# A change to a kernel

A Trainium2 kernel in raw Bass. Each change is traced through the code before it is run; then its result is given, and at the end why.

## The inputs

From the reference program:

~~~python
kernel_name = 'mk_flamingo_gated_d1_seqx_r4_c4e83a'
~~~

The reference program's inputs, by name, type and shape:

~~~text
x: float32 [8, 512, 256]
ctx_1024: float32 [8, 512, 256]
g_xattn: float32 [1]
g_ffn: float32 [1]
L0_xattn_Wq: float32 [256, 256]
L0_xattn_Wk: float32 [256, 256]
L0_xattn_Wv: float32 [256, 256]
L0_xattn_Wo: float32 [256, 256]
L0_ffn_Wg: float32 [256, 8]
L0_ffn_bg: float32 [8]
L0_ffn_W1: float32 [8, 256, 256]
L0_ffn_b1: float32 [8, 256]
L0_ffn_W2: float32 [8, 256, 256]
L0_ffn_b2: float32 [8, 256]
~~~

## The kernel

This version passes the check below. Parts that the changes do not touch are left out, as marked.

~~~python
from contextlib import ExitStack
import concourse.bass as bass
from concourse import mybir
ALU = mybir.AluOpType
ACT = mybir.ActivationFunctionType
AX = mybir.AxisListType
F32 = mybir.dt.float32
BF16 = mybir.dt.bfloat16
I32 = mybir.dt.int32
U32 = mybir.dt.uint32
P = 128
D = 256
KC = D // P
H = 16
EPS = 1e-5
GB = 4
T8 = 8
T_DVE = 4
# ... lines 19 to 26 stand in the diff
    if isinstance(value, int) and value <= 0:
        return
    eng.wait_ge(sem, value)
def wait_apart(eng, sem, value, passed):
    if isinstance(value, int) and value <= 0:
# ... lines 32 to 34 left out
class Steps:
    def __init__(self, eng, sem, call, per_call):
        self.eng, self.sem, self.base, self.per, self.at = eng, sem, call * per_call, per_call, 0
    def then(self, ins, passed=None):
        ins.then_inc(self.sem, 1)
        self.at += 1
        assert self.at <= self.per
        if passed is None:
            self.eng.wait_ge(self.sem, self.base + self.at)
        else:
            wait_apart(self.eng, self.sem, self.base + self.at, passed)
def flamingo_block(nc, x, ctx_t, g_x, g_f, w_qkvo, wg, bg, w1b, w2, b2, consts, out):
    tokens = x.shape[0]
    tiles = tokens // P
    pairs = tiles // 2
    region = tokens + P
    blocks = tiles + E
    x_v = x.rearrange("(p j) d -> p j d", p=P)
    rows = nc.dram_tensor("routed_rows", (E * region + P, ROW), F32).ap()
    with ExitStack() as stack:
        def sb(name, shape, dt=F32):
            return stack.enter_context(nc.sbuf_tensor("sb_" + name, shape, dt))
        def ps(name, shape):
            return stack.enter_context(nc.psum_tensor("ps_" + name, shape, F32))
        def sem(name):
            return stack.enter_context(nc.semaphore(name))
        cst = sb("cst", [P, C_BLK + blocks])
        wt = sb("wt", [P, 4, KC, D])
        wg_sb = sb("wg", [P, KC, E])
        bg_sb = sb("bg", [P, E])
        w2_sb = sb("w2", [P, E, KC, D])
        b2_sb = sb("b2", [P, E, D])
        gates = sb("gates", [P, 2])
        tg = sb("tg", [P, 2])
        tri = sb("tri", [P, P], BF16)
        ones = sb("ones", [P, P], BF16)
        neg_half = sb("neg_half", [P, 2])
        x_sb = sb("x", [P, tiles, D])
        ct = sb("ct", [P, KC, 2, P])
# ... lines 74 to 77 left out
        xn = sb("xn", [P, 2, D])
        xt = sb("xt", [P, KC, 2, P])
        y_q = sb("y_q", [P, 32, H])
        y_k = sb("y_k", [P, 32, H])
# ... lines 82 to 87 stand in the diff
        pe_x = sb("pe_x", [P, 2, 512])
        sm = sb("sm", [P, 2, 32])
        rs = sb("rs", [P, 2, 32])
        rt = sb("rt", [P, 2, 32])
        at = sb("at", [P, 2, GB, 4, H])
        om = sb("om", [P, 2, H, 32])
        cn = sb("cn", [P, 2, H, H])
        ot = sb("ot", [P, KC, 2, P])
        xs = sb("xs", [P, 2, ROW])
        st1 = sb("st1", [P, 2, 6])
        ve1 = sb("ve1", [P, 2])
        x1n = sb("x1n", [P, 2, D])
        x1t = sb("x1t", [P, KC, 2, P])
        lg = sb("lg", [P, 2, E])
# ... lines 102 to 106 left out
        base = sb("base", [P, E])
        rb = sb("rb", [P, 2, E])
        tot = sb("tot", [P, 2, E])
# ... lines 110 to 116 stand in the diff
        cmm = sb("cmm", [P, E, E])
        cum = sb("cum", [P, 2, E])
        org = sb("org", [P, E])
# ... lines 120 to 126 stand in the diff
        ht = [sb(f"ht_{i}", [P, KC, P]) for i in range(2)]
        yo = [sb(f"yo_{i}", [P, D]) for i in range(2)]
        yf = [sb(f"yf_{i}", [P, D]) for i in range(2)]
        tok_i = [sb(f"tok_i_{i}", [P, 1], U32) for i in range(2)]
        tr = [ps(f"tr{i}", [P, 512]) for i in range(2)]
        pr = [ps(f"pr{i}", [P, 512]) for i in range(2)]
# ... lines 133 to 135 left out
        x_in, ct_in = sem("x_in"), sem("ct_in")
        setup_step, consts_ok, zero_ok = sem("setup_step"), sem("consts_ok"), sem("zero_ok")
        tanh_ok = sem("tanh_ok")
        passed_dve, passed_pool = sem("passed_dve"), sem("passed_pool")
        ln_step, ln_var, ln_pow, ln_done = sem("ln_step"), sem("ln_var"), sem("ln_pow"), sem("ln_done")
        xt_done, xt_out = sem("xt_done"), sem("xt_out")
# ... lines 142 to 148 stand in the diff
        at_done, at_out = sem("at_done"), sem("at_out")
        sum_step, rt_done = sem("sum_step"), sem("rt_done")
        av_done = sem("av_done")
        om_done = sem("om_done")
        cn_done, ot_done, ot_out, wo_done = sem("cn_done"), sem("ot_done"), sem("ot_out"), sem("wo_done")
        res_step, res_var, res_pow, res_done = sem("res_step"), sem("res_var"), sem("res_pow"), sem("res_done")
        x1t_done, x1t_out, lg_done = sem("x1t_done"), sem("x1t_out"), sem("lg_done")
        pick_step, oh_done, rank_done = sem("pick_step"), sem("oh_done"), sem("rank_done")
        pos_step, rank_read, pos_done = sem("pos_step"), sem("rank_read"), sem("pos_done")
        routed = sem("routed")
# ... lines 159 to 165 stand in the diff
        stored = [sem(f"stored{i}") for i in range(2)]
        ident = cst[:, C_ID:C_ID + P]
        block = stack.enter_context(nc.Block())
        def slots(eng, pre, slot):
            pre()
            slot(0)
            slot(1)
            with eng.Fori(2, pairs - 1) as k:
                slot(k)
            slot(pairs - 1)
            slot(pairs)
            slot(pairs + 1)
        def has(k, shift):
            return not isinstance(k, int) or 0 <= k + shift < pairs
        def block_slots(eng, slot, skew):
            for b in range(4):
                slot(b, b, 0)
            with eng.Fori(1, blocks // 4 - 1) as turn:
                for q in range(4):
                    slot(4 * turn + q, q, turn)
            for b in range(blocks - 4, blocks + skew):
                slot(b, b % 4, b // 4)
        @block.sync
        def _(sp):
            def pre():
                sp.dma_start(cst[:], consts).then_inc(cst_in, 16)
                sp.dma_start(x_sb[:, 0:2, :], x_v[:, 0:2, :]).then_inc(x_in, 16)
                sp.dma_start(ct[:].rearrange("p a b c -> p (a b c)"), ctx_t[0]).then_inc(ct_in, 16)
                sp.dma_start(wt[:], w_qkvo).then_inc(wt_in, 16)
                sp.dma_start(gates[:, 0:1], g_x.partition_broadcast(P)).then_inc(gate_in, 16)
                sp.dma_start(gates[:, 1:2], g_f.partition_broadcast(P)).then_inc(gate_in, 16)
                sp.dma_start(wg_sb[:], wg).then_inc(gate_in, 16)
                sp.dma_start(bg_sb[:], bg.partition_broadcast(P)).then_inc(gate_in, 16)
            def load(n):
                sp.wait_ge(x_in, 16 * n)
                sp.dma_start(x_sb[:, bass.ds(2 * n, 2), :], x_v[:, bass.ds(2 * n, 2), :]).then_inc(x_in, 16)
                sp.wait_ge(v_done, n)
                sp.dma_start(ct[:].rearrange("p a b c -> p (a b c)"),
# ... lines 204 to 225 stand in the diff
        @block.tensor
# ... lines 227 to 233 stand in the diff
                        last = pe.transpose(tr[0][:, q:q + P], xn[:, s, kc * P:(kc + 1) * P], ident)
                last.then_inc(xt_done, 1)
            def project(src, w, bank, done):
                for s in range(2):
                    for kc in range(KC):
# ... lines 239 to 274 stand in the diff
                wait(pe, sub_done, 2 * n)
                if isinstance(n, int) and n == 0:
                    pe.wait_ge(zero_ok, 1)
                for s in range(2):
                    for g in range(GB):
                        for c in range(4):
                            i = (g * 4 + c) * 2 + s
                            q = s * 512 + g * P
                            last = pe.matmul(s_ps[32 * c:32 * c + H, q:q + P], lhsT=qt[:, i, :],
                                             rhs=kb[:, i, :, :].rearrange("p t j -> p (t j)"),
# ... lines 285 to 300 stand in the diff
                pe.wait_ge(vb_done, n + 1)
                wait(pe, om_done, 2 * n)
                for s in range(2):
                    pe.wait_ge(at_out, 2 * n + s + 1)
                    for g in range(GB):
                        for c in range(4):
                            i = (g * 4 + c) * 2 + s
                            q = s * 512 + g * P
                            last = pe.matmul(o_ps[32 * c:32 * c + H, q:q + P], lhsT=at[:, s, g, c, :],
                                             rhs=vb[:, i, :, :].rearrange("p t h -> p (t h)"),
                                             start=True, stop=True)
                    last.then_inc(av_done, 1)
            def transpose_o(n):
                pe.wait_ge(cn_done, n + 1)
                wait(pe, x1t_out, n)
                for kc in range(KC):
                    for s in range(2):
                        q = (kc * 2 + s) * P
                        last = pe.transpose(tr[1][:, q:q + P],
                                            cn[:, s, 8 * kc:8 * kc + 8, :].rearrange("p h i -> p (h i)"), ident)
                last.then_inc(ot_done, 1)
# ... lines 322 to 335 stand in the diff
                        last = pe.transpose(tr[1][:, q:q + P], x1n[:, s, kc * P:(kc + 1) * P], ident)
                last.then_inc(x1t_done, 1)
# ... lines 338 to 355 stand in the diff
                    scores(k)
                if has(k, -2):
# ... lines 358 to 393 stand in the diff
            def transpose_b(b, i):
                pe.wait_ge(xbn_done, b + 1)
                wait(pe, xbt_out, b - 1)
# ... lines 397 to 410 stand in the diff
                ex = pe.value_load(tab[0:1, 1, bass.ds(b, 1)], min_val=0, max_val=E - 1)
                pe.wait_ge(gelu_done, b + 1)
                wait(pe, yb_done, b - 1)
                for ic in range(KC):
                    last = pe.matmul(o_ps[:, 512 * i:512 * i + D], lhsT=ht[i][:, ic, :],
                                     rhs=w2_sb[:, bass.ds(ex, 1), ic, :].rearrange("p a d -> p (a d)"),
                                     start=(ic == 0), stop=(ic == KC - 1))
                last.then_inc(y_done, 1)
            pe.wait_ge(late_in, 32)
            pe.wait_ge(tab_done, 1)
            transpose_b(0, 0)
            def expert_slot(b, q, turn):
# ... lines 423 to 429 stand in the diff
                    layer2(b - 1, 1 - i)
            block_slots(pe, expert_slot, 1)
        @block.scalar
        def _(act):
            def copy_xt(n):
                act.wait_ge(xt_done, n + 1)
                wait(act, q_done, n)
                act.copy(xt[:].rearrange("p a b c -> p (a b c)"), tr[0][:]).then_inc(xt_out, 1)
            def copy_qt(n):
                act.wait_ge(qt_done, n + 1)
                wait(act, score_done, 2 * n)
                act.copy(qt[:].rearrange("p a b -> p (a b)"), tr[0][:]).then_inc(qt_out, 1)
# ... lines 442 to 460 stand in the diff
            def copy_at(n, s):
# ... lines 462 to 468 stand in the diff
                act.copy(ot[:].rearrange("p a b c -> p (a b c)"), tr[1][:]).then_inc(ot_out, 1)
            def copy_x1t(n):
                act.wait_ge(x1t_done, n + 1)
                wait(act, lg_done, n)
                act.copy(x1t[:].rearrange("p a b c -> p (a b c)"), tr[1][:]).then_inc(x1t_out, 1)
# ... lines 474 to 506 stand in the diff
                known = isinstance(b, int)
                if not known or b < blocks:
                    act.wait_ge(h_done, b + 1)
# ... lines 510 to 516 stand in the diff
            def copy_xbt(b, i):
                act.wait_ge(xbt_done, b + 1)
                wait(act, h_done, b - 1)
                act.copy(xbt[i][:].rearrange("p a b -> p (a b)"), tr[i][:, 0:KC * P]).then_inc(xbt_out, 1)
# ... lines 521 to 523 left out
        def _(dve):
            def norm_x(n):
                step = Steps(dve, ln_step, n, 3)
                dve.wait_ge(x_in, 16 * (n + 1))
                for s in range(2):
                    last = dve.bn_stats(st[:, s, :], x_sb[:, bass.ds(2 * n + s, 1), :].rearrange("p a d -> p (a d)"))
                step.then(last, passed_dve)
                for s in range(2):
                    last = dve.bn_aggr(mv[:, s, :], st[:, s, :])
                step.then(last)
                dve.tensor_scalar(ve[:], mv[:, :, 1], EPS, None, ALU.add).then_inc(ln_var, 1)
                dve.wait_ge(ln_pow, n + 1)
                wait(dve, xt_done, n)
                for s in range(2):
                    last = dve.tensor_scalar(xn[:, s, :], x_sb[:, bass.ds(2 * n + s, 1), :].rearrange("p a d -> p (a d)"),
                                             mv[:, s, 0:1], rstd[:, s:s + 1], ALU.subtract, ALU.mult)
                last.then_inc(ln_done, 1)
                step.then(dve.memset(st[:, 0, 0:1], 0.0))
            def turn_qk(n, done, done_t, y, bank, out_sem):
                dve.wait_ge(done, n + 1)
                wait(dve, done_t, n)
                dve.transpose(y[:].rearrange("p t h -> p h t"),
                              pr[bank][:].rearrange("p (s h i) -> p h s i", s=2, h=H)).then_inc(out_sem, 1)
            def turn_v(n):
                dve.wait_ge(v_done, n + 1)
                wait(dve, vt_done, n)
                dve.transpose(y_v[:].rearrange("p t j -> p j t"),
                              pr[0][:].rearrange("p (s h j) -> p j s h", s=2, h=H)).then_inc(yv_out, 1)
            def spread_k(n):
                dve.wait_ge(kt_out, n + 1)
                wait(dve, score_done, 2 * n)
                for t in range(T_DVE):
                    last = dve.tensor_scalar(kb[:, :, t, :], kt[:], cst[:, C_MASK + t:C_MASK + t + 1], None, ALU.mult)
                last.then_inc(kb_done, 1)
            def shift(n, s):
                dve.wait_ge(score_done, 2 * n + s + 1)
                sv = s_ps[:, 512 * s:512 * (s + 1)].rearrange("p (t j) -> p t j", j=H)
# ... lines 561 to 563 left out
                dve.tensor_tensor(pe_x[:, s, :].rearrange("p (t j) -> p t j", j=H), sv,
                                  mx[:, s, :].unsqueeze(2).broadcast_to([P, 32, H]), ALU.subtract).then_inc(sub_done, 1)
            def sums(n):
                step = Steps(dve, sum_step, n, 2)
                dve.wait_ge(exp_done, 2 * n + 2)
                step.then(dve.tensor_reduce(sm[:], pe_x[:].rearrange("p s (t j) -> p s t j", j=H), AX.X, ALU.add))
                step.then(dve.reciprocal(rs[:], sm[:]))
                wait(dve, cn_done, n)
                dve.transpose(rt[:].rearrange("p s t -> p (s t)"), rs[:].rearrange("p s t -> p (s t)")).then_inc(rt_done, 1)
            def turn_o(n):
                wait(dve, cn_done, n)
                for s in range(2):
                    dve.wait_ge(av_done, 2 * n + s + 1)
                    dve.transpose(om[:, s], o_ps[:, 512 * s:512 * (s + 1)].rearrange("p (t h) -> p h t", h=H)).then_inc(om_done, 1)
            def residual(n):
# ... lines 579 to 585 stand in the diff
                step.then(last, passed_dve)
                for s in range(2):
                    last = dve.bn_aggr(xs[:, s, D:D + 2], st1[:, s, :])
                step.then(last)
                dve.tensor_scalar(ve1[:], xs[:, :, D + 1], EPS, None, ALU.add).then_inc(res_var, 1)
                dve.tensor_copy(xs[:, :, D + 2], cst[:, bass.ds(C_TOK + 2 * n, 2)])
                dve.wait_ge(res_pow, n + 1)
                wait(dve, x1t_done, n)
                for s in range(2):
                    last = dve.tensor_scalar(x1n[:, s, :], xs[:, s, 0:D], xs[:, s, D:D + 1], xs[:, s, D + 1:D + 2],
                                             ALU.subtract, ALU.mult)
                last.then_inc(res_done, 1)
            def wide(ap):
                return ap.unsqueeze(1).broadcast_to([P, 2, E])
            def deep(ap):
                return ap.unsqueeze(2).broadcast_to([P, 2, E])
# ... lines 602 to 608 stand in the diff
                step.then(dve.tensor_reduce(lw[:], le[:], AX.X, ALU.max))
                wait(dve, rank_done, n)
                dve.tensor_tensor(oh[:], le[:], deep(lw[:]), ALU.is_equal)
                dve.tensor_tensor(oh_b[:], le[:], deep(lw[:]), ALU.is_equal).then_inc(oh_done, 1)
# ... lines 613 to 620 stand in the diff
                step.then(dve.tensor_reduce(pos[:], rb[:], AX.X, ALU.add))
                dve.tensor_copy(pos_i[:], pos[:]).then_inc(pos_done, 1)
                step.then(dve.tensor_tensor(base[:], base[:], tot[:, 0, :], ALU.add))
# ... lines 624 to 648 stand in the diff
                step = Steps(dve, setup_step, 0, 2)
                dve.memset(neg_half[:], -0.5)
                dve.memset(xs[:], 0.0)
                dve.memset(ones[:], 1.0)
                dve.memset(pad_row[:], 0.0)
                dve.memset(s_ps[:], 0.0)
                step.then(dve.memset(o_ps[:], 0.0))
                dve.memset(pad_row[:, D + 2:D + 3], 2.0 * tokens)
                dve.wait_ge(cst_in, 16)
                dve.tensor_copy(tri[:], cst[:, C_TRI:C_TRI + P])
                step.then(dve.tensor_copy(base[:], cst[:, C_BASE:C_BASE + E]))
# ... lines 660 to 684 stand in the diff
            step.then(dve.tensor_tensor(cmm[:], nb[:].unsqueeze(1).broadcast_to([P, E, E]),
                                        cst[:, C_TRI8:C_TRI8 + 64].rearrange("p (a b) -> p a b", a=E), ALU.mult))
            step.then(dve.tensor_reduce(cum[:, 0, :], cmm[:], AX.X, ALU.add))
            step.then(dve.tensor_tensor(cum[:, 1, :], cum[:, 0, :], nb[:], ALU.subtract))
            step.then(dve.scalar_tensor_tensor(org[:], cum[:, 1, :], -float(P), cst[:, C_BASE:C_BASE + E], ALU.mult, ALU.add))
            bnum = cst[:, C_BLK:C_BLK + blocks]
# ... lines 691 to 693 left out
            step.then(dve.tensor_tensor(bm[:, 0], be(cum[:, 0, :]), wb, ALU.is_le))
            step.then(dve.tensor_tensor(bm[:, 1], be(cum[:, 1, :]), wb, ALU.is_le))
            step.then(dve.tensor_tensor(bm[:, 1], bm[:, 1], bm[:, 0], ALU.subtract))
            step.then(dve.tensor_tensor(bm[:, 2], bm[:, 1], be(org[:]), ALU.mult))
            step.then(dve.tensor_reduce(br[:, 0:3], bm[:], AX.X, ALU.add))
            dve.tensor_scalar(tab[:, 1, :], br[:, 0, :], float(E - 1), None, ALU.min)
            step.then(dve.tensor_scalar(br[:, 3, :], bnum, float(P), -float(E * region), ALU.mult, ALU.add))
            step.then(dve.tensor_tensor(br[:, 3, :], br[:, 3, :], br[:, 1, :], ALU.mult))
            step.then(dve.tensor_tensor(br[:, 3, :], br[:, 3, :], br[:, 2, :], ALU.add))
            step.then(dve.tensor_scalar(tab[:, 0, :], br[:, 3, :], float(E * region), None, ALU.add))
            dve.sem_inc(tab_done, 1)
            def norm_b(b, q, turn):
                i = q % 2
                dve.wait_ge(xb_in[q], 16 * (turn + 1))
# ... lines 708 to 710 left out
            def finish(b, q, nth):
                i = q % 2
                ex = dve.value_load(tab[0:1, 1, bass.ds(b, 1)], min_val=0, max_val=E - 1)
                dve.wait_ge(y_done, b + 1)
                wait(dve, stored[i], 16 * nth)
                dve.tensor_tensor(yo[i][:], o_ps[:, 512 * i:512 * i + D],
                                  b2_sb[:, bass.ds(ex, 1), :].rearrange("p a d -> p (a d)"), ALU.add).then_inc(yb_done, 1)
                dve.tensor_copy(tok_i[i][:], xb[q][:, D + 2:D + 3])
                dve.wait_ge(yb_done, b + 1)
                dve.scalar_tensor_tensor(yf[i][:], yo[i][:], tg[:, 1:2], xb[q][:, 0:D], ALU.mult, ALU.add).then_inc(yf_done, 1)
# ... lines 721 to 730 left out
        def _(pool):
            def pow_x(n):
                pool.wait_ge(ln_var, n + 1)
                pool.tensor_tensor(rstd[:], ve[:], neg_half[:], ALU.pow).then_inc(ln_pow, 1)
            def pow_x1(n):
                pool.wait_ge(res_var, n + 1)
                pool.tensor_tensor(xs[:, :, D + 1], ve1[:], neg_half[:], ALU.pow).then_inc(res_pow, 1)
            def divide(n):
# ... lines 739 to 741 left out
                for s in range(2):
                    last = pool.tensor_tensor(cn[:, s], om[:, s, :, 0:H],
                                              rt[:, s, 0:H].unsqueeze(1).broadcast_to([P, H, H]), ALU.mult)
                last.then_inc(cn_done, 1)
            def route(n):
                pool.wait_ge(pos_done, n + 1)
                wait_apart(pool, res_done, n + 1, passed_pool)
                for s in range(2):
                    pool.indirect_dma_start(rows, bass.IndirectOffsetOnAxis(ap=pos_i[:, s:s + 1], axis=0),
                                            xs[:, s, :], None).then_inc(routed, 16)
            def slot(k):
                if has(k, -1):
# ... lines 754 to 763 stand in the diff
            slot(0)
            slot(1)
            with pool.Fori(2, pairs - 2) as k:
# ... lines 767 to 777 stand in the diff
                pool.indirect_dma_start(out, bass.IndirectOffsetOnAxis(ap=tok_i[i][:, 0:1], axis=0),
                                        yf[i][:], None, bounds_check=tokens - 1, oob_is_err=False).then_inc(stored[i], 16)
            block_slots(pool, store, 0)
def kernel(x, ctx_1024, g_xattn, g_ffn, L0_xattn_Wq, L0_xattn_Wk, L0_xattn_Wv, L0_xattn_Wo, L0_ffn_Wg,
# ... lines 782 to 791 left out
    pairs = tiles // 2
    region = tokens + P
    blocks = tiles + E
    def chunked(w):
        return np.moveaxis(w.reshape(w.shape[:-2] + (KC, P, w.shape[-1])), -3, -2)
    ctx_t = a["ctx_1024"].reshape(P, pairs, 2, KC, P).transpose(1, 4, 3, 2, 0).reshape(pairs, P, KC * 2 * P)
    w_qkvo = np.stack([chunked(a[f"L0_xattn_W{n}"].T) for n in "qkvo"], axis=1)
    w1 = chunked(a["L0_ffn_W1"]).reshape(E, P, KC * D)
    b1 = a["L0_ffn_b1"].reshape(E, KC, P).transpose(0, 2, 1)
    w1b = np.concatenate([w1, b1], axis=2)
    w2 = chunked(a["L0_ffn_W2"]).transpose(1, 0, 2, 3)
    p = np.arange(P)
    consts = np.zeros((P, C_BLK + blocks), np.float32)
    consts[:, C_ID:C_ID + P] = np.eye(P)
    consts[:, C_TRI:C_TRI + P] = p[:, None] < p[None, :]
    consts[:, C_MASK:C_MASK + T8] = (p[:, None] // H) == np.arange(T8)[None, :]
# ... lines 808 to 814 stand in the diff
    ins = {
        "x_in": a["x"].reshape(tokens, D), "ctx_in": ctx_t, "gx_in": a["g_xattn"], "gf_in": a["g_ffn"],
        "wqkvo_in": w_qkvo, "wg_in": chunked(a["L0_ffn_Wg"]), "bg_in": a["L0_ffn_bg"], "w1_in_": w1b,
        "w2_in": w2, "b2_in": a["L0_ffn_b2"].reshape(-1), "consts_in": consts,
# ... lines 819 to 822 left out
    out = nc.dram_tensor("out_rows", (tokens, D), F32, kind="ExternalOutput").ap()
# ... lines 824 to 826 left out
~~~

## The check

Each version is built for the chip and then run in the instruction-level simulator with its race detector on. The run must end, and the outputs must be finite and agree with the reference within bounds. A version can fail by a data race, a semaphore race, a deadlock, NaN or inf, wrong values, a read of memory that it has not written, or a refusal by the build. The simulator fills memory that was never written with NaN and refuses most reads of bytes that still belong to an earlier tile.

## Change 1, to the kernel above

~~~diff
--- before.py
+++ after.py
@@ -19,8 +19,7 @@
 E = 8
 ROW = D + 4
 C_ID, C_TRI, C_MASK, C_REV, C_BASE, C_TRI8 = 0, P, 2 * P, 2 * P + 8, 2 * P + 16, 2 * P + 24
-C_LANE = C_TRI8 + 64
-C_TOK = C_LANE + 1
+C_TOK = C_TRI8 + 64
 C_NUM = C_TOK + 32
 C_BLK = C_NUM + 32
 def wait(eng, sem, value):
@@ -82,6 +81,7 @@
         y_v = sb("y_v", [P, 32, H])
         qt = sb("qt", [P, 32, H])
         kt = sb("kt", [P, 32, H])
+        vt = sb("vt", [P, 32, H])
         kb = sb("kb", [P, 32, T8, H])
         vb = sb("vb", [P, 32, T8, H])
         mx = sb("mx", [P, 2, 32])
@@ -110,7 +110,7 @@
         pos = sb("pos", [P, 2])
         pos_i = sb("pos_i", [P, 2], U32)
         pad_row = sb("pad_row", [P, ROW])
-        pad_i = sb("pad_i", [P, E], U32)
+        pad_i = sb("pad_i", [P, E], I32)
         cnt = sb("cnt", [P, E])
         nbm = sb("nbm", [P, E, 32])
         nb = sb("nb", [P, E])
@@ -120,7 +120,7 @@
         bm = sb("bm", [P, 3, blocks, E])
         br = sb("br", [P, 4, blocks])
         tab = sb("tab", [P, 2, blocks], I32)
-        w1_sb = [sb(f"w1_{i}", [P, KC * D + KC]) for i in range(2)]
+        w1_sb = [sb(f"w1_{i}", [P, KC * D + KC]) for i in range(4)]
         xb = [sb(f"xb_{i}", [P, ROW]) for i in range(4)]
         xbn = [sb(f"xbn_{i}", [P, D]) for i in range(2)]
         xbt = [sb(f"xbt_{i}", [P, KC, P]) for i in range(2)]
@@ -142,7 +142,7 @@
         q_done, k_done, v_done = sem("q_done"), sem("k_done"), sem("v_done")
         yq_out, yk_out, yv_out = sem("yq_out"), sem("yk_out"), sem("yv_out")
         qt_done, kt_done, vt_done = sem("qt_done"), sem("kt_done"), sem("vt_done")
-        qt_out, kt_out = sem("qt_out"), sem("kt_out")
+        qt_out, kt_out, vt_out = sem("qt_out"), sem("kt_out"), sem("vt_out")
         kb_done, vb_done = sem("kb_done"), sem("vb_done")
         score_done = sem("score_done")
         max_done, sub_done, exp_done = sem("max_done"), sem("sub_done"), sem("exp_done")
@@ -159,7 +159,7 @@
         pad_done, pad_in = sem("pad_done"), sem("pad_in")
         tab_step, tab_done = sem("tab_step"), sem("tab_done")
         xb_in = [sem(f"xb_in{i}") for i in range(4)]
-        w1_in = [sem(f"w1_in{i}") for i in range(2)]
+        w1_in = [sem(f"w1_in{i}") for i in range(4)]
         xbn_done, xbt_done, xbt_out = sem("xbn_done"), sem("xbt_done"), sem("xbt_out")
         h_done, gelu_done = sem("h_done"), sem("gelu_done")
         y_done, yb_done, yf_done = sem("y_done"), sem("yb_done"), sem("yf_done")
@@ -204,22 +204,26 @@
                              ctx_t[bass.ds(n, 1)].rearrange("a p f -> p (a f)")).then_inc(ct_in, 16)
             pre()
             load(1)
+            sp.wait_ge(consts_ok, 1)
+            sp.dma_start(rows[E * region:E * region + P, :], pad_row[:]).then_inc(pad_in, 16)
             sp.dma_start(w2_sb[:], w2).then_inc(late_in, 16)
             sp.dma_start(b2_sb[:].rearrange("p e d -> p (e d)"), b2.partition_broadcast(P)).then_inc(late_in, 16)
             with sp.Fori(2, pairs) as n:
                 load(n)
+            sp.wait_ge(pad_done, 1)
+            for e in range(E):
+                row = sp.value_load(pad_i[0:1, e:e + 1], min_val=0, max_val=E * region)
+                sp.dma_start(rows[bass.ds(row, P), :], pad_row[:]).then_inc(pad_in, 16)
             sp.wait_ge(tab_done, 1)
             sp.wait_ge(routed, 32 * pairs)
             sp.wait_ge(pad_in, 16 * (E + 1))
             def fetch(b, q, turn):
-                i = q % 2
                 row = sp.value_load(tab[0:1, 0, bass.ds(b, 1)], min_val=0, max_val=E * region)
                 ex = sp.value_load(tab[0:1, 1, bass.ds(b, 1)], min_val=0, max_val=E - 1)
                 wait(sp, yf_done, b - 3)
                 sp.dma_start(xb[q][:], rows[bass.ds(row, P), :]).then_inc(xb_in[q], 16)
-                wait(sp, h_done, b - 1)
-                wait(sp, gelu_done, b - 1)
-                sp.dma_start(w1_sb[i][:], w1b[bass.ds(ex, 1)].rearrange("a p f -> p (a f)")).then_inc(w1_in[i], 16)
+                wait(sp, gelu_done, b - 3)
+                sp.dma_start(w1_sb[q][:], w1b[bass.ds(ex, 1)].rearrange("a p f -> p (a f)")).then_inc(w1_in[q], 16)
             block_slots(sp, fetch, 0)
             for i in range(2):
                 sp.wait_ge(stored[i], 8 * blocks)
@@ -227,7 +231,7 @@
         def _(pe):
             def transpose_x(n):
                 pe.wait_ge(ln_done, n + 1)
-                wait(pe, vb_done, n)
+                wait(pe, qt_out, n)
                 for kc in range(KC):
                     for s in range(2):
                         q = (kc * 2 + s) * P
@@ -239,36 +243,38 @@
                         last = pe.matmul(pr[bank][:, s * D:(s + 1) * D], lhsT=src[:, kc, s, :],
                                          rhs=wt[:, w, kc, :], start=(kc == 0), stop=(kc == KC - 1))
                 last.then_inc(done, 1)
+            def project_k(n):
+                pe.wait_ge(ct_in, 16 * (n + 1))
+                wait(pe, yq_out, n)
+                wait(pe, oh_done, n - 2)
+                project(ct, 1, 1, k_done)
+            def project_v(n):
+                wait(pe, yv_out, n)
+                wait(pe, rank_read, n - 2)
+                project(ct, 2, 0, v_done)
             def project_q(n):
                 pe.wait_ge(xt_out, n + 1)
-                wait(pe, yv_out, n)
-                wait(pe, oh_done, n - 2)
-                project(xt, 0, 0, q_done)
-            def project_k(n):
-                pe.wait_ge(ct_in, 16 * (n + 1))
-                wait(pe, yk_out, n)
-                wait(pe, rank_read, n - 2)
-                project(ct, 1, 1, k_done)
-            def project_v(n):
-                pe.wait_ge(yq_out, n + 1)
-                project(ct, 2, 0, v_done)
+                pe.wait_ge(yk_out, n + 1)
+                project(xt, 0, 1, q_done)
             def transpose_y(y, bank, done):
                 for g in range(GB):
                     last = pe.transpose(tr[bank][:, g * P:(g + 1) * P],
                                         y[:, T8 * g:T8 * (g + 1), :].rearrange("p t h -> p (t h)"), ident)
                 last.then_inc(done, 1)
+            def transpose_k(n):
+                pe.wait_ge(yk_out, n + 1)
+                pe.wait_ge(xt_out, n + 1)
+                transpose_y(y_k, 0, kt_done)
+            def transpose_v(n):
+                pe.wait_ge(yv_out, n + 1)
+                wait(pe, vt_out, n)
+                wait(pe, ot_out, n - 1)
+                transpose_y(y_v, 1, vt_done)
             def transpose_q(n):
                 pe.wait_ge(yq_out, n + 1)
+                pe.wait_ge(kt_out, n + 1)
+                wait(pe, at_out, 2 * n - 1)
                 transpose_y(y_q, 0, qt_done)
-            def transpose_k(n):
-                pe.wait_ge(yk_out, n + 1)
-                wait(pe, at_out, 2 * n - 1)
-                transpose_y(y_k, 1, kt_done)
-            def transpose_v(n):
-                pe.wait_ge(yv_out, n + 1)
-                wait(pe, at_out, 2 * n)
-                pe.wait_ge(qt_out, n + 1)
-                transpose_y(y_v, 0, vt_done)
             def scores(n):
                 pe.wait_ge(qt_out, n + 1)
                 pe.wait_ge(kb_done, 2 * n + 2)
@@ -285,16 +291,14 @@
                                              start=True, stop=True)
                     last.then_inc(score_done, 1)
             def transpose_a(n, more):
-                for s, bank in ((0, 1), (1, 0)):
+                for s in range(2):
                     pe.wait_ge(exp_done, 2 * n + s + 1)
-                    if s == 0:
-                        pe.wait_ge(kt_out, n + 1)
-                    else:
-                        pe.wait_ge(vb_done, n + 1)
-                        if more:
-                            pe.wait_ge(qt_out, n + 2)
+                    if more:
+                        pe.wait_ge((kt_out, vt_out)[s], n + 2)
+                    elif s == 1:
+                        pe.wait_ge(ot_out, n)
                     for g in range(GB):
-                        last = pe.transpose(tr[bank][:, g * P:(g + 1) * P],
+                        last = pe.transpose(tr[s][:, g * P:(g + 1) * P],
                                             pe_x[:, s, g * P:(g + 1) * P], ident)
                     last.then_inc(at_done, 1)
             def values(n):
@@ -322,14 +326,12 @@
             def project_o(n, more):
                 pe.wait_ge(ot_out, n + 1)
                 if more:
-                    pe.wait_ge(yk_out, n + 3)
+                    pe.wait_ge(yv_out, n + 3)
                 wait(pe, rank_read, n)
-                project(ot, 3, 1, wo_done)
-            def transpose_x1(n, more):
+                project(ot, 3, 0, wo_done)
+            def transpose_x1(n, halves):
                 pe.wait_ge(res_done, n + 1)
-                if more:
-                    pe.wait_ge(kt_out, n + 3)
-                wait(pe, at_out, min(2 * n + 3, 2 * pairs) if isinstance(n, int) else 2 * n + 3)
+                pe.wait_ge(at_out, halves)
                 for kc in range(KC):
                     for s in range(2):
                         q = (kc * 2 + s) * P
@@ -338,18 +340,18 @@
             def logits(n, more):
                 pe.wait_ge(x1t_out, n + 1)
                 if more:
-                    pe.wait_ge(yv_out, n + 3)
+                    pe.wait_ge(yq_out, n + 3)
                 wait(pe, oh_done, n)
                 for s in range(2):
                     for kc in range(KC):
-                        last = pe.matmul(pr[0][:, s * E:(s + 1) * E], lhsT=x1t[:, kc, s, :],
+                        last = pe.matmul(pr[1][:, s * E:(s + 1) * E], lhsT=x1t[:, kc, s, :],
                                          rhs=wg_sb[:, kc, :], start=(kc == 0), stop=(kc == KC - 1))
                 last.then_inc(lg_done, 1)
             def ranks(n):
                 pe.wait_ge(oh_done, n + 1)
                 rhs = oh_b[:].rearrange("p s e -> p (s e)")
-                pe.matmul(pr[1][:, 0:2 * E], lhsT=tri[:], rhs=rhs, start=True, stop=True)
-                pe.matmul(pr[1][:, 2 * E:4 * E], lhsT=ones[:], rhs=rhs, start=True, stop=True).then_inc(rank_done, 1)
+                pe.matmul(pr[0][:, 0:2 * E], lhsT=tri[:], rhs=rhs, start=True, stop=True)
+                pe.matmul(pr[0][:, 2 * E:4 * E], lhsT=ones[:], rhs=rhs, start=True, stop=True).then_inc(rank_done, 1)
             def slot(k):
                 more = has(k, 1)
                 if has(k, 0):
@@ -358,36 +360,35 @@
                     ranks(k - 2)
                 if more:
                     transpose_x(k + 1)
+                    project_k(k + 1)
                 if has(k, -1):
                     transpose_o(k - 1)
                 if more:
+                    project_v(k + 1)
+                    transpose_k(k + 1)
                     project_q(k + 1)
-                    project_k(k + 1)
-                    project_v(k + 1)
+                    transpose_v(k + 1)
                 if has(k, -1):
                     project_o(k - 1, more)
+                if has(k, 0):
+                    transpose_a(k, more)
                 if more:
                     transpose_q(k + 1)
-                if has(k, 0):
-                    transpose_a(k, more)
-                if more:
-                    transpose_k(k + 1)
-                    transpose_v(k + 1)
                 if has(k, 0):
                     values(k)
                 if has(k, -1):
-                    transpose_x1(k - 1, more)
+                    transpose_x1(k - 1, 2 * k + 2 if has(k, 0) else 2 * pairs)
                     logits(k - 1, more)
             def pre():
                 pe.wait_ge(cst_in, 16)
                 transpose_x(0)
                 pe.wait_ge(wt_in, 16)
-                project_q(0)
                 project_k(0)
                 project_v(0)
+                transpose_k(0)
+                project_q(0)
+                transpose_v(0)
                 transpose_q(0)
-                transpose_k(0)
-                transpose_v(0)
                 pe.wait_ge(gate_in, 64)
                 pe.wait_ge(consts_ok, 1)
             slots(pe, pre, slot)
@@ -397,14 +398,15 @@
                 for kc in range(KC):
                     last = pe.transpose(tr[i][:, kc * P:(kc + 1) * P], xbn[i][:, kc * P:(kc + 1) * P], ident)
                 last.then_inc(xbt_done, 1)
-            def layer1(b, i, nth):
+            def layer1(b, q, turn):
+                i = q % 2
                 pe.wait_ge(xbt_out, b + 1)
-                pe.wait_ge(w1_in[i], 16 * (nth + 1))
+                pe.wait_ge(w1_in[q], 16 * (turn + 1))
                 wait(pe, gelu_done, b - 1)
                 for ic in range(KC):
                     for kc in range(KC):
                         last = pe.matmul(pr[i][:, ic * P:(ic + 1) * P],
-                                         lhsT=w1_sb[i][:, kc * D + ic * P:kc * D + (ic + 1) * P],
+                                         lhsT=w1_sb[q][:, kc * D + ic * P:kc * D + (ic + 1) * P],
                                          rhs=xbt[i][:, kc, :], start=(kc == 0), stop=(kc == KC - 1))
                 last.then_inc(h_done, 1)
             def layer2(b, i):
@@ -423,7 +425,7 @@
                 i = q % 2
                 known = isinstance(b, int)
                 if not known or b < blocks:
-                    layer1(b, i, 2 * turn + q // 2)
+                    layer1(b, q, turn)
                 if not known or b + 1 < blocks:
                     transpose_b(b + 1, 1 - i)
                 if not known or b > 0:
@@ -442,19 +444,23 @@
             def copy_kt(n):
                 act.wait_ge(kt_done, n + 1)
                 wait(act, kb_done, 2 * n)
-                act.copy(kt[:].rearrange("p a b -> p (a b)"), tr[1][:]).then_inc(kt_out, 1)
-            def spread(dst, src, mask_from, mask_to):
-                for t in range(mask_from, mask_to):
-                    last = act.activation(dst[:, :, t, :], src, ACT.Copy, scale=cst[:, C_MASK + t:C_MASK + t + 1])
+                act.copy(kt[:].rearrange("p a b -> p (a b)"), tr[0][:]).then_inc(kt_out, 1)
+            def copy_vt(n):
+                act.wait_ge(vt_done, n + 1)
+                wait(act, vb_done, n)
+                act.copy(vt[:].rearrange("p a b -> p (a b)"), tr[1][:]).then_inc(vt_out, 1)
+            def spread(dst, src, first):
+                for t in range(first, T8):
+                    last = act.activation(dst[:, :, t, :], src[:], ACT.Copy, scale=cst[:, C_MASK + t:C_MASK + t + 1])
                 return last
             def spread_k(n):
                 wait(act, score_done, 2 * n)
                 act.wait_ge(kt_out, n + 1)
-                spread(kb, kt[:], T_DVE, T8).then_inc(kb_done, 1)
+                spread(kb, kt, T_DVE).then_inc(kb_done, 1)
             def spread_v(n):
-                act.wait_ge(vt_done, n + 1)
                 wait(act, av_done, 2 * n)
-                spread(vb, tr[0][:].rearrange("p (q h) -> p q h", h=H), 0, T8).then_inc(vb_done, 1)
+                act.wait_ge(vt_out, n + 1)
+                spread(vb, vt, 0).then_inc(vb_done, 1)
             def exps(n, s):
                 act.wait_ge(sub_done, 2 * n + s + 1)
                 act.activation(pe_x[:, s, :], pe_x[:, s, :], ACT.Exp, scale=float(H) ** -0.5).then_inc(exp_done, 1)
@@ -462,7 +468,7 @@
                 act.wait_ge(at_done, 2 * n + s + 1)
                 wait(act, av_done, 2 * n)
                 act.copy(at[:, s].rearrange("p g c i -> p (g c) i"),
-                         tr[1 - s][:].rearrange("p (q w) -> p q w", w=32)[:, :, 0:H]).then_inc(at_out, 1)
+                         tr[s][:].rearrange("p (q w) -> p q w", w=32)[:, :, 0:H]).then_inc(at_out, 1)
             def copy_ot(n):
                 act.wait_ge(ot_done, n + 1)
                 wait(act, wo_done, n)
@@ -474,33 +480,34 @@
             def slot(k):
                 more = has(k, 1)
                 if has(k, 0):
+                    spread_v(k)
+                if more:
+                    copy_xt(k + 1)
+                if has(k, 0):
                     exps(k, 0)
-                if more:
-                    copy_xt(k + 1)
                 if has(k, -1):
                     copy_ot(k - 1)
                 if has(k, 0):
                     exps(k, 1)
                 if more:
-                    copy_qt(k + 1)
+                    copy_kt(k + 1)
+                    spread_k(k + 1)
+                    copy_vt(k + 1)
                 if has(k, 0):
                     copy_at(k, 0)
                     copy_at(k, 1)
                 if more:
-                    copy_kt(k + 1)
-                    spread_k(k + 1)
+                    copy_qt(k + 1)
                 if has(k, -1):
                     copy_x1t(k - 1)
-                if more:
-                    spread_v(k + 1)
             def pre():
                 act.wait_ge(gate_in, 64)
                 act.activation(tg[:], gates[:], ACT.Tanh).then_inc(tanh_ok, 1)
                 copy_xt(0)
-                copy_qt(0)
                 copy_kt(0)
                 spread_k(0)
-                spread_v(0)
+                copy_vt(0)
+                copy_qt(0)
             slots(act, pre, slot)
             def expert_slot(b, q, turn):
                 i = q % 2
@@ -510,7 +517,7 @@
                     wait(act, y_done, b - 1)
                     for ic in range(KC):
                         last = act.activation(ht[i][:, ic, :], pr[i][:, ic * P:(ic + 1) * P], ACT.Gelu,
-                                              bias=w1_sb[i][:, KC * D + ic:KC * D + ic + 1])
+                                              bias=w1_sb[q][:, KC * D + ic:KC * D + ic + 1])
                     last.then_inc(gelu_done, 1)
                 if not known or b + 1 < blocks:
                     copy_xbt(b + 1, 1 - i)
@@ -579,7 +586,7 @@
                 step = Steps(dve, res_step, n, 3)
                 dve.wait_ge(wo_done, n + 1)
                 wait(dve, routed, 32 * n)
-                step.then(dve.scalar_tensor_tensor(xs[:, :, 0:D], pr[1][:].rearrange("p (s d) -> p s d", s=2), tg[:, 0:1],
+                step.then(dve.scalar_tensor_tensor(xs[:, :, 0:D], pr[0][:].rearrange("p (s d) -> p s d", s=2), tg[:, 0:1],
                                                    x_sb[:, bass.ds(2 * n, 2), :], ALU.mult, ALU.add))
                 for s in range(2):
                     last = dve.bn_stats(st1[:, s, :], xs[:, s, 0:D])
@@ -602,7 +609,7 @@
             def pick(n):
                 step = Steps(dve, pick_step, n, 5)
                 dve.wait_ge(lg_done, n + 1)
-                step.then(dve.tensor_tensor(lg[:], pr[0][:, 0:2 * E].rearrange("p (s e) -> p s e", s=2), wide(bg_sb[:]), ALU.add))
+                step.then(dve.tensor_tensor(lg[:], pr[1][:, 0:2 * E].rearrange("p (s e) -> p s e", s=2), wide(bg_sb[:]), ALU.add))
                 step.then(dve.tensor_reduce(lm[:], lg[:], AX.X, ALU.max))
                 step.then(dve.tensor_tensor(lg[:], lg[:], deep(lm[:]), ALU.is_equal))
                 step.then(dve.tensor_tensor(le[:], lg[:], wide(cst[:, C_REV:C_REV + E]), ALU.mult))
@@ -613,8 +620,8 @@
             def place(n):
                 step = Steps(dve, pos_step, n, 6)
                 dve.wait_ge(rank_done, n + 1)
-                dve.tensor_copy(tot[:].rearrange("p s e -> p (s e)"), pr[1][:, 2 * E:4 * E])
-                step.then(dve.tensor_tensor(rb[:], pr[1][:, 0:2 * E].rearrange("p (s e) -> p s e", s=2), wide(base[:]), ALU.add))
+                dve.tensor_copy(tot[:].rearrange("p s e -> p (s e)"), pr[0][:, 2 * E:4 * E])
+                step.then(dve.tensor_tensor(rb[:], pr[0][:, 0:2 * E].rearrange("p (s e) -> p s e", s=2), wide(base[:]), ALU.add))
                 dve.sem_inc(rank_read, 1)
                 step.then(dve.tensor_tensor(rb[:, 1, :], rb[:, 1, :], tot[:, 0, :], ALU.add))
                 step.then(dve.tensor_tensor(rb[:], rb[:], oh[:], ALU.mult))
@@ -624,25 +631,26 @@
                 step.then(dve.tensor_tensor(base[:], base[:], tot[:, 1, :], ALU.add))
             def slot(k):
                 more = has(k, 1)
-                if has(k, -1):
-                    turn_o(k - 1)
                 if has(k, 0):
                     shift(k, 0)
                     shift(k, 1)
                 if has(k, -2):
                     place(k - 2)
                 if more:
-                    turn_qk(k + 1, q_done, qt_done, y_q, 0, yq_out)
                     turn_qk(k + 1, k_done, kt_done, y_k, 1, yk_out)
                     turn_v(k + 1)
+                if has(k, 2):
+                    norm_x(k + 2)
+                if more:
+                    turn_qk(k + 1, q_done, qt_done, y_q, 1, yq_out)
                 if has(k, 0):
                     sums(k)
+                if more:
+                    spread_k(k + 1)
                 if has(k, -1):
                     residual(k - 1)
-                if more:
-                    spread_k(k + 1)
-                if has(k, 2):
-                    norm_x(k + 2)
+                if has(k, 0):
+                    turn_o(k)
                 if has(k, -1):
                     pick(k - 1)
             def pre():
@@ -660,25 +668,23 @@
                 dve.sem_inc(zero_ok, 1)
                 dve.sem_inc(consts_ok, 1)
                 norm_x(0)
-                turn_qk(0, q_done, qt_done, y_q, 0, yq_out)
                 turn_qk(0, k_done, kt_done, y_k, 1, yk_out)
                 turn_v(0)
+                turn_qk(0, q_done, qt_done, y_q, 1, yq_out)
+                norm_x(1)
                 spread_k(0)
-                norm_x(1)
                 dve.wait_ge(gate_in, 64)
                 dve.wait_ge(tanh_ok, 1)
-            def slot_(k):
+            pre()
+            slot(0)
+            slot(1)
+            with dve.Fori(2, pairs - 2) as k:
                 slot(k)
-            pre()
-            slot_(0)
-            slot_(1)
-            with dve.Fori(2, pairs - 2) as k:
-                slot_(k)
             for k in range(pairs - 2, pairs + 2):
-                slot_(k)
+                slot(k)
             step = Steps(dve, tab_step, 0, 17)
             step.then(dve.tensor_tensor(cnt[:], base[:], cst[:, C_BASE:C_BASE + E], ALU.subtract))
-            dve.tensor_scalar(pad_i[:], base[:], cst[:, C_LANE:C_LANE + 1], None, ALU.add).then_inc(pad_done, 1)
+            dve.tensor_copy(pad_i[:], base[:]).then_inc(pad_done, 1)
             step.then(dve.tensor_tensor(nbm[:], cnt[:].unsqueeze(2).broadcast_to([P, E, 32]),
                                         cst[:, C_NUM:C_NUM + 32].unsqueeze(1).broadcast_to([P, E, 32]), ALU.is_gt))
             step.then(dve.tensor_reduce(nb[:], nbm[:], AX.X, ALU.add))
@@ -754,10 +760,10 @@
                     divide(k - 1)
                 if has(k, -2):
                     route(k - 2)
+                if has(k, 2):
+                    pow_x(k + 2)
                 if has(k, -1):
                     pow_x1(k - 1)
-                if has(k, 2):
-                    pow_x(k + 2)
             pool.wait_ge(consts_ok, 1)
             pow_x(0)
             pow_x(1)
@@ -767,11 +773,6 @@
                 slot(k)
             for k in range(pairs - 2, pairs + 2):
                 slot(k)
-            pool.wait_ge(pad_done, 1)
-            for e in range(E):
-                pool.indirect_dma_start(rows, bass.IndirectOffsetOnAxis(ap=pad_i[:, e:e + 1], axis=0),
-                                        pad_row[:], None).then_inc(pad_in, 16)
-            pool.dma_start(rows[E * region:E * region + P, :], pad_row[:]).then_inc(pad_in, 16)
             def store(b, q, turn):
                 i = q % 2
                 wait_apart(pool, yf_done, b + 1, passed_pool)
@@ -808,7 +809,6 @@
     consts[:, C_REV:C_REV + E] = E - np.arange(E)
     consts[:, C_BASE:C_BASE + E] = region * np.arange(E)
     consts[:, C_TRI8:C_TRI8 + E * E] = (np.arange(E)[None, :] <= np.arange(E)[:, None]).reshape(-1)
-    consts[:, C_LANE] = p
     consts[:, C_TOK:C_TOK + tiles] = tiles * p[:, None] + np.arange(tiles)[None, :]
     consts[:, C_NUM:C_NUM + 32] = P * np.arange(32)
     consts[:, C_BLK:C_BLK + blocks] = np.arange(blocks)
~~~

### Trace

1. The hunks in order.
- Constants: C_LANE goes, and C_TOK starts at C_TRI8+64.
- Buffers: `vt` is new, `pad_i` becomes I32 and `w1_sb` grows to 4. Semaphores: `vt_out` is new and `w1_in` grows to 4.
- SP: the pad writes move here, eight of them through `value_load` of `pad_i`. `fetch` indexes w1 by q.
- PE: banks and order change. tr0 carries x, k, a0, q; tr1 carries o, v, a1, x1; pr0 carries ranks, v, o; pr1 carries k, q, logits.
- Layer 1 uses w1[q].
- ACT: `copy_vt` is new, `spread_v` moves to the head of the slot, `copy_at` reads tr[s].
- DVE: the order is k, v, norm_x, q, sums, spread_k, residual, turn_o, pick, and the pr reads swap banks.
- Pool: pow_x goes before pow_x1, and the pads are removed.

2. Space: tiles is at most 32 by C_NUM, so x is 32768 B, kb and vb 16384 each, w2 16384, wt and b2 8192 each, w1 4*2056 = 8224. With the rest the printed buffers come to about 170,000 B. The Trainium skill's SBUF page gives about 208 KiB usable. The unseen lines would need some 40 KB more, which the small statistics buffers do not suggest. Closed.

3. tr0 in slot k. `transpose_x(k+1)` has `wait(pe, qt_out, n)` with n=k+1, so copy_qt(k) has left. transpose_k waits `xt_out` k+2. transpose_a s=0 waits `kt_out` n+2 = k+2. transpose_q(k+1) waits at_out 2(k+1)-1 = 2k+1, which is copy_at(k,0). In slot pairs-1, `more` is false and s=0 has no such wait: is q(pairs-1) still being read? `scores(k)` already waited qt_out pairs. Safe.

4. tr1 in slot k. transpose_o(k-1) waits x1t_out k-1. In slot 1 that value is 0 and is skipped, with a(0,1) as the previous tenant: values(0) on PE waited at_out 2 in slot 0. transpose_v(k+1) waits ot_out k; transpose_a s=1 waits vt_out k+2, or ot_out pairs-1 in slot pairs-1. x1 waits at_out 2k+2, or 2*pairs in slot pairs, where project_o has waited ot_out pairs. The next transpose_o finds x1t_out. Every tenant is drained.

5. pr0: ranks(k-2) waits oh_done k-1, and pick(k-2) follows residual(k-2), the reader of project_o(k-2). project_v(k+1) waits rank_read k-1, which is place(k-2), and yv_out k+1. project_o waits yv_out k+2 while `more`; in slot pairs-1 rank_read pairs-2 covers ranks(pairs-3), and in slot pairs rank_read pairs-1 covers ranks(pairs-2).

6. pr1: project_k(k+1) waits yq_out k+1 and oh_done k-1, thus q(k) and logits(k-2) are read. project_q waits yk_out k+2, logits waits yq_out k+2. In slot pairs-1 the q data was waited for in slot pairs-2, and oh_done pairs-2 frees logits(pairs-3). No bank is shared at once.

7. SBUF reuse. vt is first written by copy_vt(0) in ACT `pre`; spread_v(0) waits vt_out 1, and copy_vt(k+1) waits vb_done k+1. spread_v(k) waits av_done 2k before overwriting vb. qt: copy_qt(k+1) waits score_done 2k+2. xt: copy_xt waits q_done n. ct: load waits v_done, and project_v still follows project_k on PE. om: turn_o(k) waits cn_done k, the divide that read om last. rt is written under the same wait.

8. Can the new order lock? The prologue on PE: x, k, v, transpose_k (yk_out 1, xt_out 1), project_q, transpose_v, transpose_q (yq_out 1, kt_out 1). ACT: xt, kt, spread_k, vt, qt. DVE: norm_x(0), k, v, q, norm_x(1), spread_k. norm_x(1) needs x_in 32, which load(1) issues before its v_done wait. It drains.

9. Slot k, middle: PE scores, ranks and transpose_x need only slot k-1 results. DVE does shift, then place(k-2) after ranks, then turn_k. transpose_o(k-1) needs cn_done k: divide(k-1) needs sums(k-1) and turn_o(k-1), both DVE slot k-1.
norm_x(k+2) needs pow_x(k+2), behind divide(k-1) and route(k-2); route needs place(k-2), earlier on DVE. Then turn_q, sums and spread_k (kt_out k+2; ACT copies kt before copy_at). residual(k-1) needs project_o and pow_x1(k-1), which Pool reaches after pow_x. turn_o(k) needs values(k), which PE issues before transpose_x1; values needs om_done 2k from slot k-1.
ACT's exps(k,1) precedes copy_kt and waits only for shift; copy_x1t is last. No cycle appears. The loops end at pairs-2 or pairs-3, and k+1 or k+2 stays below pairs.

10. Pad writes. After all places, base[e] = e*region + count, identical on every partition since `ones` sums all rows. Lane 0's value plus `bass.ds(row, P)` names the same rows as base+p did. The bound E*region + P equals the rows of `rows`. pad_i is written before `pad_done`, which SP waits on. pad_row: both memsets precede the base copy that `step.then` waits on, and the early DMA waits consts_ok, raised after that; VectorE is strict FIFO by the skill.

11. Do SP's pads collide with Pool's routed writes, which may still be in flight? Routed rows of expert e lie below e*region + count; pads cover the next P rows, and region = tokens + P keeps them inside. The trash rows start at E*region. Bytes are disjoint; a detector treating an indirect write as the whole tensor is the remaining doubt. Reads wait `routed` 32*pairs and `pad_in` 144 = 16*9, all nine increments.

12. w1: fetch b waits gelu_done b-3, so block b-4, last tenant of q, has finished matmul and bias read. w1_in[q] rises 16 a turn and layer1 waits 16(turn+1). ACT reads the bias after h_done, behind that wait. The tail uses b//4, which continues the turns.

13. Every bank and buffer reuse checked is closed by a wait, and no lock is found. The riskiest new access is the SP pad DMA beside Pool's indirect writes; it is closed by disjoint rows and by `sp.wait_ge(pad_in, 16 * (E + 1))` before fetch. A pass is expected.

Verdict before the run: it passes the check (chance of passing: 80 in 100).

### Result

The version passed the check.

## Why change 1 passed

A near version deadlocked:

~~~text
DeadlockException: Deadlock detected!
simulate(): machine quiescent with 7 timeline(s) still parked — deadlock:
  Core 0: DVE waits for PL, PL waits for DVE.
  The program has branches, so an instruction said to be still to come may never run.
  Core 0: DVE is stuck at I-2164 (EventSemaphore, just before kernel.py:545): ln_pow (Sem114) is 3 and must be >= 4. PL I-3029 (TensorTensor, kernel.py:740) would add 1, but comes 1 instruction after I-3027, where PL is stuck; 1 more instruction would add to it.
[cut]
~~~

From that version to this one:

~~~diff
--- before.py
+++ after.py
@@ -761,8 +761,8 @@
                 if has(k, -2):
                     route(k - 2)
+                if has(k, 2):
+                    pow_x(k + 2)
                 if has(k, -1):
                     pow_x1(k - 1)
-                if has(k, 2):
-                    pow_x(k + 2)
             pool.wait_ge(consts_ok, 1)
             pow_x(0)
~~~

The place most easily broken is the order of the two powers on Pool, because DVE's order changed too. In `slot(k)` DVE now runs `norm_x(k + 2)` before `residual(k - 1)`. `norm_x` stops at `dve.wait_ge(ln_pow, n + 1)`, which only `pow_x` raises. `residual` is what raises `res_var`, and `pow_x1` waits for that. Pool therefore has to issue `pow_x(k + 2)` ahead of `pow_x1(k - 1)`, and the change moves it there.

The near version kept `pow_x1` first. `ln_pow` reached 3 through `pow_x(0)`, `pow_x(1)` and, in slot 0, `pow_x(2)`. In slot 1 DVE needs 4 for `norm_x(3)`. Pool is likely held at `pool.wait_ge(res_var, n + 1)` in `pow_x1(0)`, while `residual(0)` sits on DVE behind `norm_x(3)`. The message gives the counts 3 and 4 and the DVE–PL cycle, but does not name the wait at I-3027.

The rule comes from the code: two queues that hand work back and forth must take the exchanges in a compatible order. The kernel before the change also ran `pow_x1` first, and was protected because its DVE ran `residual(k - 1)` before `norm_x(k + 2)`.

The simulator pass shows nothing about a chip (not run).

The trace in hindsight. Step 9 decided it: `norm_x(k+2)` needs `pow_x(k+2)`, "behind divide(k-1) and route(k-2)", and Pool reaches `pow_x1(k-1)` "after pow_x". With the opposite order on Pool the two queues form the cycle the near version ran into. The last step named the pad DMA as the riskiest access instead, and step 9 did not say that the opposite Pool order would lock.

The result settles, for the simulator, the doubt in step 11 about pad writes beside the indirect writes, and the space doubt. Step 2 rested on left-out buffers and on a guess at their size.

To carry over. When a step on one engine's queue is moved ahead of another, check that every engine it hands work back and forth with takes the exchanges in a compatible order; here `norm_x` before `residual` on DVE requires `pow_x` before `pow_x1` on Pool.
